# A change to a kernel

A Trainium2 kernel in raw Bass. Each change is traced through the code before it is run; then its result is given, and at the end why.

## The inputs

The reference program's inputs, by name, type and shape:

~~~text
x: float32 [64, 64, 128]
ctx_1024: float32 [64, 64, 128]
mask_BxS2_bk0: bool [64, 64]
L0_attn_params: float32 [16, 36]
L0_attn_Wv: float32 [128, 128]
L0_attn_bv: float32 [128]
L0_attn_Wo: float32 [128, 128]
L0_attn_bo: float32 [128]
L0_xattn_W_Q: float32 [128, 1024]
L0_xattn_W_K: float32 [128, 1024]
L0_xattn_W_V: float32 [128, 1024]
L0_xattn_W_O: float32 [1024, 128]
L0_ffn_Wqkv: float32 [6, 128, 3072]
L0_ffn_q_scale: float32 [6, 64]
L0_ffn_k_scale: float32 [6, 64]
L0_ffn_Wo: float32 [6, 1024, 128]
L0_ffn_ln_g: float32 [6, 128]
L0_ffn_ln_b: float32 [6, 128]
L0_ffn_W1: float32 [6, 128, 682]
L0_ffn_b1: float32 [6, 682]
L0_ffn_W2: float32 [6, 341, 128]
L0_ffn_b2: float32 [6, 128]
~~~

## The kernel

This version passes the check below. Parts that the changes do not touch are left out, as marked.

~~~python
import numpy as np
from contextlib import ExitStack
import concourse.bass as bass
from concourse import mybir
FP32, BF16, I32, U8 = mybir.dt.float32, mybir.dt.bfloat16, mybir.dt.int32, mybir.dt.uint8
ALU = mybir.AluOpType
ACT = mybir.ActivationFunctionType
AX = mybir.AxisListType
BATCH, SEQ, DIM = 64, 64, 128
TILES = BATCH * SEQ // 128
HEADS, PAIRS = 16, 8
HD = 64
SD = DIM // HEADS
DEPTH, WINDOW = 6, 32
INNER = HEADS * HD
FF = int(DIM * 4 * 2 / 3)
FF_CHUNKS = [(c * 128, min(128, FF - c * 128)) for c in range(3)]
MASKED = -1.0e37
RSQRT_MAGIC = float(0x5F3759DF)
EPS = 1e-5
class Names:
    pass
def at_least(eng, sem, value):
    if not isinstance(value, int) or value > 0:
        eng.wait_ge(sem, value)
def hold(eng, held):
    eng.sem_inc(held, 1)
def capped(value, most):
    return min(value, most) if isinstance(value, int) else value
def flat(ap):
    return ap.rearrange("p a b -> p (a b)")
def build(nc, x, ctx_in, mask, params, wvT, bv, woT_a, bo, wq, wk, wv, wo_x, wqkv, q_scale, k_scale, wo,
          ln_gT, ln_bT, w1, b1T, w2, b2, c_ident, c_shift, c_causal, c_rot, c_heads8, out):
    es = ExitStack()
    with es:
        def sb(name, shape, dt=FP32):
            return es.enter_context(nc.sbuf_tensor(name, shape, dt))
        def sem(name):
            return es.enter_context(nc.semaphore(name))
        m = Names()
        m.x, m.ctx_in, m.mask, m.params, m.wvT, m.bv = x, ctx_in, mask, params, wvT, bv
        m.woT_a, m.bo, m.wq, m.wk, m.wv, m.wo_x = woT_a, bo, wq, wk, wv, wo_x
        m.wqkv, m.q_scale, m.k_scale, m.wo, m.ln_gT, m.ln_bT = wqkv, q_scale, k_scale, wo, ln_gT, ln_bT
        m.w1, m.b1T, m.w2, m.b2, m.c_ident, m.c_shift = w1, b1T, w2, b2, c_ident, c_shift
        m.c_causal, m.c_rot, m.c_heads8, m.out = c_causal, c_rot, c_heads8, out
        m.X = sb("X", [128, TILES, DIM])
        m.Y = sb("Y", [128, TILES, DIM])
        m.WA = sb("WA", [128, 2, 2 * INNER])
        m.WV = sb("WV", [128, INNER])
        m.WO = sb("WO", [128, 2, PAIRS * DIM])
        m.W1 = sb("W1", [128, 2 * FF])
        m.W2 = sb("W2", [128, 2, 3 * DIM])
        m.ident = sb("ident", [128, 128])
        m.identb = sb("identb", [128, 128], BF16)
        m.causalb = sb("causalb", [128, 512], BF16)
        m.rot = sb("rot", [128, 2, 2, HD])
        m.tables = sb("tables", [128, DEPTH, 2, 2, 2, HD // 2])
        m.heads8 = sb("heads8", [128, HEADS])
        m.gcol = sb("gcol", [128, DEPTH])
        m.bcol = sb("bcol", [128, DEPTH])
        m.b1col = sb("b1col", [128, 2, 3, DEPTH])
        m.ones = sb("ones", [1, 128])
# ... lines 63 to 68 stand in the diff
        m.rstd_in = sb("rstd_in", [128, 2])
        m.nmr_in = sb("nmr_in", [128, 2])
        m.borow = sb("borow", [1, DIM])
        m.tril = sb("tril", [128, SD])
        m.trilbd = sb("trilbd", [128, 128])
        m.trilT = sb("trilT", [128, 128])
        m.wqk = sb("wqk", [128, 128])
        m.wvT_sb = sb("wvT_sb", [128, 128])
        m.woT_sb = sb("woT_sb", [128, 128])
        m.mask8 = sb("mask8", [128, BATCH * SEQ // 4], I32)
        m.maskb = sb("maskb", [128, BATCH * SEQ], BF16)
        m.ctx_sb = sb("ctx_sb", [128, 4, DIM])
        m.ystat = sb("ystat", [128, 2, DIM])
        m.xcT = sb("xcT", [128, 2, 256])
        m.sq = sb("sq", [128, 2, 1024])
        m.ss = sb("ss", [128, 2, 32])
        m.ssm = sb("ssm", [128, 2, 32])
        m.bits = sb("bits", [128, 2, 32], I32)
        m.seed = sb("seed", [128, 2, 32], I32)
        m.rn = sb("rn", [128, 4, 32])
        m.rn_a = sb("rn_a", [128, 32])
        m.rn_b = sb("rn_b", [128, 32])
        m.R = sb("R", [128, 2, 2, 1024])
        m.qT = sb("qT", [128, 2, 1024])
        m.kT = sb("kT", [128, 2, 1024])
        m.V = sb("V", [128, 4, 1024])
        m.P = sb("P", [128, 2, 1024])
        m.mx = sb("mx", [128, 16])
        m.PT = sb("PT", [128, 2, 1024])
        m.row_sum = sb("row_sum", [128, 16])
        m.inv_sum = sb("inv_sum", [128, 2, 16])
        m.OT = sb("OT", [128, 2, 1024])
        m.ys = sb("ys", [128, 2, DIM])
        m.stats = sb("stats", [128, 6])
        m.mv = sb("mv", [128, 2, 2])
        m.vare = sb("vare", [128, 1])
        m.rstd = sb("rstd", [128, 2])
        m.nmr = sb("nmr", [128, 2])
        m.xn = sb("xn", [128, 2, DIM])
        m.xnT = sb("xnT", [128, 2, 128])
        m.G = sb("G", [128, 2, 3, 128])
        m.H = sb("H", [128, 2, 3, 128])
        m.spare = sb("spare", [128, 1])
        m.psum = es.enter_context(nc.psum_tensor("bank", [128, 4096], FP32))
        m.bank = [m.psum[:, n * 512:(n + 1) * 512] for n in range(8)]
        m.self_V = flat(m.sq[:, :, :])[:, 0:576].rearrange("p (t b c n) -> p t b c n", t=4, b=2, n=SD + 1)
        m.self_xm = m.OT[:, :, 0:512].rearrange("p t (b n) -> p t b n", b=2)
        m.self_tT = m.xnT[:, :, :]
        m.xsT, m.ctxT = m.xcT[:, :, 0:128], m.xcT[:, :, 128:256]
        m.cross_wv = m.V[:, 3, :]
        m.scales = flat(m.kT[:, :, :])[:, 0:4 * DEPTH * HD].rearrange("p (n s l d) -> p n s l d", n=2, s=2, l=DEPTH)
# ... lines 120 to 125 stand in the diff
        m.late_loads = late_loads(m)
        m.sync, m.tensor, m.scalar, m.vector, m.gpsimd = [], [], [], [], []
        setup(nc, sem, m)
        self_attention(nc, sem, m)
        cross_attention(nc, sem, m)
        local(nc, sem, m)
        with nc.Block() as block:
            @block.sync
            def _(sp):
                for stage in m.sync:
                    stage(sp)
            @block.tensor
            def _(pe):
                for stage in m.tensor:
                    stage(pe)
            @block.scalar
            def _(act):
                for stage in m.scalar:
                    stage(act)
            @block.vector
            def _(dve):
                for stage in m.vector:
                    stage(dve)
            @block.gpsimd
            def _(pool):
                for stage in m.gpsimd:
                    stage(pool)
def late_loads(m):
    loads = [
        (m.causal, m.c_causal), (m.rot[:, :, :, :], m.c_rot), (m.gcol[:, :], m.ln_gT), (m.bcol[:, :], m.ln_bT),
        (m.mask8[:, :], m.mask.to_broadcast([128, BATCH * SEQ // 4])),
    ]
    for side in range(2):
        for c, (at, rows) in enumerate(FF_CHUNKS):
            loads.append((m.b1col[0:rows, side, c, :], m.b1T[side * FF + at:side * FF + at + rows, :]))
    half = HD // 2
    for n, s in enumerate((m.q_scale, m.k_scale)):
        wide = s.rearrange("l (a d) -> a l d", a=1)
        loads.append((m.scales[:, n, 0, :, :], wide.to_broadcast([128, DEPTH, HD])))
        for to, frm in ((0, half), (half, 0)):
            loads.append((m.scales[:, n, 1, :, to:to + half],
                          wide[:, :, frm:frm + half].to_broadcast([128, DEPTH, half])))
    return loads
def setup(nc, sem, m):
    early, zeroed, tril_in = sem("setup_early"), sem("setup_zeroed"), sem("setup_tril_in")
    made, turned, copied = sem("setup_made"), sem("setup_turned"), sem("setup_copied")
    x_tiles = m.x.rearrange("(t b) s d -> (b s) t d", b=2)
    first = [(m.ident[:, :], m.c_ident), (m.heads8[:, :], m.c_heads8), (m.wvT_sb[:, :], m.wvT), (m.woT_sb[:, :], m.woT_a),
             (m.bvcol[:, :], m.bv.rearrange("o p -> p o")), (m.borow[:, :], m.bo)]
    @m.sync.append
    def _(sp):
        sp.dma_start(m.X[:, 0:8, :], x_tiles[:, 0:8, :]).then_inc(m.x_in[0], 16)
        sp.wait_ge(zeroed, 1)
        for i in range(SD):
            off = i * (i + 1) // 2
            sp.dma_start(m.tril[i:128:SD, 0:i + 1], m.params[:, off:off + i + 1],
# ... lines 182 to 189 stand in the diff
        pool.memset(m.self_V, 1.0)
        pool.memset(m.ystat[:, :, :], 0.0)
        pool.memset(m.ys[:, :, :], 0.0)
    @m.vector.append
    def _(dve):
        dve.wait_ge(early, 16 * len(first))
        dve.wait_ge(tril_in, 16 * SD)
        dve.tensor_tensor(m.trilbd[:, :].rearrange("p (h j) -> p h j", j=SD),
                          m.tril[:, :].unsqueeze(1).to_broadcast([128, HEADS, SD]),
# ... lines 199 to 205 stand in the diff
        pe.transpose(m.bank[0][:, 0:128], m.trilbd[:, :], m.ident[:, :]).then_inc(turned, 1)
# ... lines 207 to 212 stand in the diff
            act.dma_start(dst, src, allow_slow_non_contiguous=True).then_inc(early, 16)
        act.wait_ge(turned, 1)
# ... lines 215 to 220 stand in the diff
    sp.dma_start(m.WV[:, :], m.wqkv[l, :, 2 * INNER:3 * INNER]).then_inc(m.w_v, 16)
def load_output_weights(sp, m, l, par):
    sp.dma_start(m.WO[:, par, :].rearrange("p (c n) -> p c n", n=DIM),
                 m.wo[l, :, :].rearrange("(c p) n -> p c n", p=128)).then_inc(m.w_out, 16)
def load_first_ff(sp, m, l):
    sp.dma_start(m.W1[:, :], m.w1[l, :, :]).then_inc(m.w_1, 16)
def load_second_ff(sp, m, l, par):
    at, rows = FF_CHUNKS[2]
    sp.dma_start(m.W2[:, par, 0:2 * DIM].rearrange("p (c n) -> p c n", n=DIM),
                 m.w2[l, 0:at, :].rearrange("(c p) n -> p c n", p=128)).then_inc(m.w_2, 16)
    sp.dma_start(m.W2[0:rows, par, 2 * DIM:3 * DIM], m.w2[l, at:FF, :]).then_inc(m.w_2, 16)
    sp.dma_start(m.W2[rows:rows + 1, par, 2 * DIM:3 * DIM], m.b2[l:l + 1, :]).then_inc(m.w_2, 16)
def self_attention(nc, sem, m):
    N = TILES
    b = m.bank
    V_BANK, OUT, TURNED_IN, SCORE_SIDE, O_TURNED = b[6], b[7], b[5], b[7], b[6]
    PT_BANK = (b[4], b[5])
    s_all = m.psum[:, 0:2048].rearrange("p (g c) -> p g c", c=512)[:, :, 0:256].rearrange("p g (j k) -> p g j k", k=SEQ)
    o_all = m.psum[:, 2048:3072].rearrange("p (e c) -> p e c", c=512)[:, :, 0:72].rearrange("p e (c n) -> p e c n", n=SD + 1)
    s = Names()
    s.stats_in, s.var_in, s.vare_in, s.pow_in = (sem("self_stats_in"), sem("self_var_in"), sem("self_vare_in"),
                                                 sem("self_pow_in"))
    s.rstd_in, s.x0 = sem("self_rstd_in"), sem("self_x0")
    s.x_turned, s.x_copied, s.masked = sem("self_x_turned"), sem("self_x_copied"), sem("self_masked")
    s.side, s.side_copied, s.v, s.v_copied = sem("self_side"), sem("self_side_copied"), sem("self_v"), sem("self_v_copied")
    s.scores, s.mx, s.less, s.probs = sem("self_scores"), sem("self_mx"), sem("self_less"), sem("self_probs")
    s.p_turned, s.p_copied = sem("self_p_turned"), sem("self_p_copied")
# ... lines 248 to 254 stand in the diff
    def _(sp):
        x_tiles = m.x.rearrange("(t b) s d -> (b s) t d", b=2)
        for c in range(1, 4):
            sp.dma_start(m.X[:, 8 * c:8 * c + 8, :], x_tiles[:, 8 * c:8 * c + 8, :]).then_inc(m.x_in[c], 16)
        for dst, src in m.late_loads:
            sp.dma_start(dst, src).then_inc(m.late_in, 16)
        for dst, w in ((m.WA[:, 1, 0:INNER], m.wq), (m.WA[:, 1, INNER:2 * INNER], m.wk), (m.cross_wv, m.wv)):
            sp.dma_start(dst, w).then_inc(m.cross_w, 16)
        sp.dma_start(m.WO[:, 1, :].rearrange("p (c n) -> p c n", n=DIM),
                     m.wo_x.rearrange("(c p) n -> p c n", p=128)).then_inc(m.cross_w, 16)
        for c in range(4):
            load_input_weights(sp, m, 0, 0, c)
        load_value_weights(sp, m, 0)
        load_output_weights(sp, m, 0, 0)
        load_first_ff(sp, m, 0)
        load_second_ff(sp, m, 0, 0)
    @m.tensor.append
    def _(pe):
        mm = nc.tensor.matmul
        def turned(dst, src):
            return nc.tensor.transpose(dst, src, m.ident[:, :])
        def head_outputs(t):
            if exists(t):
                pe.wait_ge(s.p_copied, 2 * t + 2)
                pe.wait_ge(s.v_copied, t + 1)
                for c in range(PAIRS):
                    for e, bb in ((0, 0), (1, 1), (0, 1), (1, 0)):
                        rows, q = slice(64 * e, 64 * e + 64), slice(64 * bb, 64 * bb + 64)
                        at = c * 128 + bb * 64
                        last = mm(o_all[q, e, c, :], m.PT[rows, t % 2, at:at + 64], m.self_V[rows, t % 4, bb, c, :],
                                  start=True, stop=True)
                        if c == PAIRS - 1 and (e, bb) in ((0, 1), (1, 0)):
                            last.then_inc(s.o, 1)
        def scores(t):
            if exists(t):
                pe.wait_ge(s.side_copied, t + 1)
                pe.wait_ge(s.masked, t + 1)
                at_least(pe, s.less, t)
                for bb in range(2):
                    for g in range(4):
                        rows = slice(32 * g, 32 * g + 32)
                        last = mm(b[g][64 * bb:64 * bb + 64, 0:256], m.self_tT[rows, t % 2, bb * 64:bb * 64 + 64],
                                  m.self_xm[rows, t % 2, bb, :], start=True, stop=True)
                        if bb == 1:
                            last.then_inc(s.scores, 1)
        def outputs_turned(t):
            if exists(t):
                pe.wait_ge(s.normal, t + 1)
                pe.wait_ge(s.v_copied, min(t + 3, N))
                turned(O_TURNED[:, 0:128], m.G[:, t % 2, 0, :]).then_inc(s.o_turned, 1)
        def inputs_turned(t):
            if exists(t):
                pe.wait_ge(s.x0, t + 1)
                turned(TURNED_IN[:, 0:128], m.xn[:, t % 2, :]).then_inc(s.x_turned, 1)
        def probs_turned(t, j):
            if exists(t):
                pe.wait_ge(s.probs, t + 1)
                for n in range(4):
                    at = j * 512 + n * 128
                    last = turned(PT_BANK[j][:, n * 128:(n + 1) * 128], m.P[:, t % 2, at:at + 128])
                last.then_inc(s.p_turned, 1)
        def score_side(t):
            if exists(t):
                pe.wait_ge(s.x_copied, t + 1)
                at_least(pe, s.y1, t - 3)
                mm(SCORE_SIDE[:, 0:128], m.wqk[:, :], m.xsT[:, t % 2, :], start=True, stop=True).then_inc(s.side, 1)
        def values(t):
            if exists(t):
                at_least(pe, s.o_copied, t - 2)
                at_least(pe, s.v_copied, t)
                cols = m.wvT_sb[:, :].rearrange("p (c e d) -> p e c d", e=2, d=SD)
                for bb in range(2):
                    for e in range(2):
                        last = mm(V_BANK[64 * e:64 * e + 64, bb * 64:bb * 64 + 64], m.xsT[:, t % 2, bb * 64:bb * 64 + 64],
                                  cols[:, e, :, :], start=True, stop=True)
                last.then_inc(s.v, 1)
        def out_projection(t):
            if exists(t):
                pe.wait_ge(s.o_copied, t + 1)
# ... lines 334 to 341 stand in the diff
            outputs_turned(i - 3)
            inputs_turned(i)
            probs_turned(i - 2, 0)
            score_side(i)
            probs_turned(i - 2, 1)
            values(i)
            out_projection(i - 3)
    @m.scalar.append
    def _(act):
        def copy(dst, src):
            return nc.scalar.activation(dst, src, ACT.Copy)
        def values_out(t):
            if exists(t):
                act.wait_ge(s.v, t + 1)
                copy(m.self_V[:, t % 4, :, :, 0:SD].rearrange("p b c d -> p (b c) d"),
                     V_BANK[:, 0:128].rearrange("p (n d) -> p n d", d=SD)).then_inc(s.v_copied, 1)
        def exponents(t):
            if exists(t):
                act.wait_ge(s.less, t + 1)
                nc.scalar.activation(m.P[:, t % 2, :], m.P[:, t % 2, :], ACT.Exp, scale=SD ** -0.5).then_inc(s.probs, 1)
        def input_normalised(t):
            if exists(t):
                act.wait_ge(s.rstd_in, t + 1)
                nc.scalar.activation(m.xn[:, t % 2, :], m.X[:, t, :], ACT.Identity, scale=m.rstd_in[:, t % 2:t % 2 + 1],
                                     bias=m.nmr_in[:, t % 2:t % 2 + 1]).then_inc(s.x0, 1)
        def outputs_out(t):
            if exists(t):
                act.wait_ge(s.o_turned, t + 1)
                copy(m.G[:, t % 2, 1, :], O_TURNED[:, 0:128]).then_inc(s.o_copied, 1)
        def inputs_out(t):
            if exists(t):
                act.wait_ge(s.x_turned, t + 1)
                copy(m.xsT[:, t % 2, :], TURNED_IN[:, 0:128]).then_inc(s.x_copied, 1)
        def normalised(t):
            if exists(t):
                act.wait_ge(s.rstd, t + 1)
                nc.scalar.activation(m.Y[:, t, :], m.X[:, t, :], ACT.Identity, scale=m.rstd[:, t % 2:t % 2 + 1],
                                     bias=m.nmr[:, t % 2:t % 2 + 1]).then_inc(s.xn, 1)
        def score_side_out(t):
            if exists(t):
                act.wait_ge(s.side, t + 1)
                copy(m.self_tT[:, t % 2, :], SCORE_SIDE[:, 0:128]).then_inc(s.side_copied, 1)
        def probs_out(t, j):
            if exists(t):
                act.wait_ge(s.p_turned, 2 * t + j + 1)
                copy(m.PT[:, t % 2, j * 512:(j + 1) * 512], PT_BANK[j][:, :]).then_inc(s.p_copied, 1)
        for i in range(N + 4):
            values_out(i - 1)
            exponents(i - 2)
            input_normalised(i)
            outputs_out(i - 3)
            inputs_out(i)
            normalised(i - 4)
            score_side_out(i)
            probs_out(i - 2, 0)
            probs_out(i - 2, 1)
    @m.vector.append
    def _(dve):
        tt = nc.vector.tensor_tensor
        def input_statistics(t):
            if exists(t):
                if t % 8 == 0:
                    dve.wait_ge(m.x_in[t // 8], 16)
                at_least(dve, s.x0, t - 1)
                at_least(dve, s.var_in, t)
                nc.vector.bn_stats(m.stats_in[:, :], m.X[:, t, :]).then_inc(s.stats_in, 1)
                dve.wait_ge(s.stats_in, t + 1)
                nc.vector.bn_aggr(m.mv_in[:, t % 2, :], m.stats_in[:, :]).then_inc(s.var_in, 1)
# ... lines 410 to 415 stand in the diff
                at_least(dve, s.var, t)
                dve.wait_ge(s.y1, t + 1)
                nc.vector.bn_stats(m.stats[:, :], x).then_inc(s.stats, 1)
                dve.wait_ge(s.stats, t + 1)
                nc.vector.bn_aggr(m.mv[:, t % 2, :], m.stats[:, :]).then_inc(s.var, 1)
        def outputs_normal(t):
            if exists(t):
                inv = m.inv_sum[:, 0, :].rearrange("p (e c) -> p e c", e=2)
                dve.wait_ge(s.o, 2 * t + 2)
                nc.vector.reciprocal(inv, o_all[:, :, :, SD]).then_inc(s.inverse, 1)
                dve.wait_ge(s.inverse, t + 1)
                tt(m.G[:, t % 2, 0, :].rearrange("p (c e d) -> p e c d", e=2, d=SD), o_all[:, :, :, 0:SD],
                   inv.unsqueeze(3).to_broadcast([128, 2, PAIRS, SD]), ALU.mult).then_inc(s.normal, 1)
        def less_maximum(t):
            if exists(t):
                mx = m.mx[:, :].rearrange("p (g j) -> p g j", j=4)
                dve.wait_ge(s.scores, 4 * t + 4)
                nc.vector.tensor_reduce(mx, s_all, AX.X, ALU.max).then_inc(s.mx, 1)
                dve.wait_ge(s.mx, t + 1)
                tt(m.P[:, t % 2, :].rearrange("p (g j k) -> p g j k", j=4, k=SEQ), s_all,
                   mx.unsqueeze(3).to_broadcast([128, 4, 4, SEQ]), ALU.subtract).then_inc(s.less, 1)
        def constants_made(i):
            if i == 0:
                dve.wait_ge(m.late_in, 16 * len(m.late_loads))
                dve.tensor_copy(m.identb[:, :], m.ident[:, :])
                dve.tensor_copy(m.causalb[:, :], m.causal)
            elif 1 <= i < 5:
                words = slice((i - 1) * 256, i * 256)
                dve.tensor_scalar(m.maskb[:, (i - 1) * 1024:i * 1024], m.mask8[:, words].bitcast(U8), MASKED, None,
                                  ALU.mult)
            elif 5 <= i < 13:
                n, frm, s = (i - 5) // 4, (i - 5) // 2 % 2, (i - 5) % 2
                to = frm if s == 0 else 1 - frm
                at = slice(to * HD // 2, (to + 1) * HD // 2)
                tt(m.tables[:, :, n, frm, s, :], m.scales[:, n, s, :, at],
                   m.rot[:, n, s, at].unsqueeze(1).to_broadcast([128, DEPTH, HD // 2]), ALU.mult)
        for i in range(N + 5):
            input_statistics(i)
            constants_made(i - 10)
            added(i - 4)
            outputs_normal(i - 3)
            less_maximum(i - 1)
    @m.gpsimd.append
    def _(pool):
        tt = nc.gpsimd.tensor_tensor
        def input_deviation(t):
            if exists(t):
                one = slice(t % 2, t % 2 + 1)
                pool.wait_ge(s.var_in, t + 1)
                nc.gpsimd.tensor_scalar(m.vare[:, :], m.mv_in[:, t % 2, 1:2], EPS, None, ALU.add).then_inc(s.vare_in, 1)
                pool.wait_ge(s.vare_in, t + 1)
                tt(m.rstd_in[:, one], m.vare[:, :], m.minus_half[:, :], ALU.pow).then_inc(s.pow_in, 1)
                pool.wait_ge(s.pow_in, t + 1)
                nc.gpsimd.tensor_scalar(m.nmr_in[:, one], m.mv_in[:, t % 2, 0:1], m.rstd_in[:, one], -1.0,
                                        ALU.mult, ALU.mult).then_inc(s.rstd_in, 1)
        def deviation(t):
            if exists(t):
                one = slice(t % 2, t % 2 + 1)
                pool.wait_ge(s.var, t + 1)
                nc.gpsimd.tensor_scalar(m.vare[:, :], m.mv[:, t % 2, 1:2], EPS, None, ALU.add).then_inc(s.vare, 1)
                at_least(pool, s.xn, t - 1)
                pool.wait_ge(s.vare, t + 1)
                tt(m.rstd[:, one], m.vare[:, :], m.minus_half[:, :], ALU.pow).then_inc(s.pow, 1)
                pool.wait_ge(s.pow, t + 1)
                nc.gpsimd.tensor_scalar(m.nmr[:, one], m.mv[:, t % 2, 0:1], m.rstd[:, one], -1.0, ALU.mult, ALU.mult)\
                    .then_inc(s.rstd, 1)
        def inputs_masked(t):
            if exists(t):
                pool.wait_ge(s.x_copied, t + 1)
                x = m.xsT[:, t % 2, :].rearrange("p (b k) -> p b k", k=SEQ)
# ... lines 486 to 495 stand in the diff
    S_BANK, QT_BANK, KT_BANK = (b[0], b[3]), (b[1], b[2]), (b[0], b[3])
    V_BANK, PT_BANK, PV_BANK = (b[5], b[1]), (b[6], b[7]), (b[2], b[4])
    OUT, TURNED_IN = b[7], b[4]
    WQ, WK, WV, WO = m.WA[:, 1, 0:INNER], m.WA[:, 1, INNER:2 * INNER], m.cross_wv, m.WO[:, 1, :]
    def pair(name):
        return [sem(f"cross_{name}_0"), sem(f"cross_{name}_1")]
    s = Names()
    s.ctx = [sem(f"cross_ctx_{n}") for n in range(4)]
    s.x_turned, s.x_copied = sem("cross_x_turned"), sem("cross_x_copied")
    s.q, s.q_copied, s.k, s.k_copied = pair("q"), pair("q_copied"), pair("k"), pair("k_copied")
    s.v, s.v_copied = pair("v"), pair("v_copied")
    s.scores, s.mx, s.less, s.probs = sem("cross_scores"), pair("mx"), pair("less"), pair("probs")
    s.row_sum, s.inverse, s.normal = pair("row_sum"), pair("inverse"), pair("normal")
    s.p_turned, s.p_copied = pair("p_turned"), pair("p_copied")
    s.o, s.o_copied, s.wo, s.y1 = sem("cross_o"), pair("o_copied"), sem("cross_wo"), sem("cross_y1")
    s.stats, s.var, s.vare, s.pow = sem("cross_stats"), sem("cross_var"), sem("cross_vare"), sem("cross_pow")
    s.rstd, s.xn = sem("cross_rstd"), sem("cross_xn")
    def exists(t):
        return 0 <= t < N
    @m.sync.append
    def _(sp):
        ctx_tiles = m.ctx_in.rearrange("(t b) s d -> t (b s) d", b=2)
        for t in range(N):
            at_least(sp, s.x_turned, t - 3)
            sp.dma_start(m.ctx_sb[:, t % 4, :], ctx_tiles[t, :, :]).then_inc(s.ctx[t % 4], 16)
    @m.tensor.append
    def _(pe):
        mm = nc.tensor.matmul
        def turned(dst, src):
            return nc.tensor.transpose(dst, src, m.ident[:, :])
        def inputs_turned(t):
            if exists(t):
                at_least(pe, s.o_copied[1], t - 1)
                turned(TURNED_IN[:, 0:128], m.Y[:, t, :])
                pe.wait_ge(s.ctx[t % 4], 16 * (t // 4) + 16)
                turned(TURNED_IN[:, 128:256], m.ctx_sb[:, t % 4, :]).then_inc(s.x_turned, 1)
        def out_projection(t):
            if exists(t):
                pe.wait_ge(s.o_copied[0], t + 1)
                pe.wait_ge(s.o_copied[1], t + 1)
                for c in range(PAIRS):
                    at = (c % 2) * 512 + c // 2 * 128
                    last = mm(OUT[:, 0:128], m.OT[:, t % 2, at:at + 128], WO[:, c * 128:(c + 1) * 128],
                              start=(c == 0), stop=(c == PAIRS - 1))
                last.then_inc(s.wo, 1)
        def queries(t, j):
            if exists(t):
                pe.wait_ge(s.x_copied, t + 1)
# ... lines 544 to 547 left out
                for n in range(4):
                    at = j * 512 + n * 128
                    last = mm(QT_BANK[j][:, n * 128:(n + 1) * 128], WQ[:, at:at + 128], m.xsT[:, t % 2, :],
                              start=True, stop=True)
                last.then_inc(s.q[j], 1)
        def keys(t, j):
            if exists(t):
                at_least(pe, s.less[j], t)
                for n in range(4):
                    at = j * 512 + n * 128
                    last = mm(KT_BANK[j][:, n * 128:(n + 1) * 128], WK[:, at:at + 128], m.ctxT[:, t % 2, :],
                              start=True, stop=True)
                last.then_inc(s.k[j], 1)
        def probs_turned(t, j):
            if exists(t):
# ... lines 563 to 565 left out
                for n in range(4):
                    at = j * 512 + n * 128
                    last = turned(PT_BANK[j][:, n * 128:(n + 1) * 128], m.P[:, t % 2, at:at + 128])
                last.then_inc(s.p_turned[j], 1)
        def scores(t):
            if exists(t):
# ... lines 572 to 577 left out
                for a, bb in crossed:
                    half, seq = slice(64 * a, 64 * a + 64), 2 * t + bb
                    row = m.maskb[half, seq * SEQ:(seq + 1) * SEQ]
                    mm(S_BANK[a][64 * bb:64 * bb + 64, :], m.identb[half, half],
                       row.unsqueeze(1).to_broadcast([64, PAIRS, SEQ]), start=True, stop=False)
                for hp in range(PAIRS):
                    for a, bb in crossed:
                        head, at = slice(64 * a, 64 * a + 64), hp * 128 + bb * 64
                        last = mm(S_BANK[a][64 * bb:64 * bb + 64, hp * 64:(hp + 1) * 64], m.qT[head, t % 2, at:at + 64],
# ... lines 587 to 589 left out
        def head_outputs(t):
            if exists(t):
# ... lines 592 to 594 left out
                for j in range(4):
                    for bb in range(2):
                        for e, a in ((0, 0), (1, 1), (0, 1), (1, 0)):
                            rows, head = slice(64 * e, 64 * e + 64), slice(64 * a, 64 * a + 64)
                            vals, probs = bb * 512 + j * 128 + a * 64, (4 * a + j) * 128 + bb * 64
                            last = mm(PV_BANK[e][head, j * 128 + bb * 64:j * 128 + bb * 64 + 64],
# ... lines 601 to 604 left out
        def values(t, bb):
            if exists(t):
                cols = WV.rearrange("p (j e n) -> p e j n", e=2, n=128)
                for e in range(2):
                    last = mm(V_BANK[bb][64 * e:64 * e + 64, :], m.ctxT[:, t % 2, bb * 64:bb * 64 + 64],
# ... lines 610 to 625 left out
    def _(act):
        def copy(dst, src):
            return nc.scalar.activation(dst, src, ACT.Copy)
# ... lines 629 to 657 left out
        def normalised(t):
            if exists(t):
                act.wait_ge(s.rstd, t + 1)
                nc.scalar.activation(m.Y[:, t, :], m.X[:, t, :], ACT.Identity, scale=m.rstd[:, t % 2:t % 2 + 1],
                                     bias=m.nmr[:, t % 2:t % 2 + 1]).then_inc(s.xn, 1)
# ... lines 663 to 678 left out
    def _(dve):
        tt = nc.vector.tensor_tensor
        def by_head(ap):
            return ap.rearrange("p (n k) -> p n k", k=SEQ)
        def less_maximum(t, a):
            if exists(t):
                mx = m.mx[:, 8 * a:8 * a + 8]
                dve.wait_ge(s.scores, 2 * t + 2)
                nc.vector.tensor_reduce(mx, by_head(S_BANK[a][:, :]), AX.X, ALU.max).then_inc(s.mx[a], 1)
                dve.wait_ge(s.mx[a], t + 1)
                tt(by_head(m.P[:, t % 2, a * 512:(a + 1) * 512]), by_head(S_BANK[a][:, :]),
                   mx.unsqueeze(2).to_broadcast([128, 8, SEQ]), ALU.subtract).then_inc(s.less[a], 1)
        def inverse_sums(t, a):
            if exists(t):
                row_sum = m.row_sum[:, 8 * a:8 * a + 8]
                dve.wait_ge(s.probs[a], t + 1)
                nc.vector.tensor_reduce(row_sum, by_head(m.P[:, t % 2, a * 512:(a + 1) * 512]), AX.X, ALU.add)\
# ... lines 696 to 698 left out
        def added(t):
            if exists(t):
                dve.wait_ge(s.wo, t + 1)
                x = m.X[:, t, :]
                tt(x, x, OUT[:, 0:128], ALU.add).then_inc(s.y1, 1)
                at_least(dve, s.rstd, t - 1)
# ... lines 705 to 715 left out
    def _(pool):
        tt = nc.gpsimd.tensor_tensor
        def probs_scaled(t, a):
            if exists(t):
                pool.wait_ge(s.inverse[a], t + 1)
                part = m.P[:, t % 2, a * 512:(a + 1) * 512].rearrange("p (n k) -> p n k", k=SEQ)
                tt(part, part, m.inv_sum[:, t % 2, 8 * a:8 * a + 8].unsqueeze(2).to_broadcast([128, 8, SEQ]),
                   ALU.mult).then_inc(s.normal[a], 1)
        def inverse_deviation(t):
            if exists(t):
                one = slice(t % 2, t % 2 + 1)
                pool.wait_ge(s.var, t + 1)
                nc.gpsimd.tensor_scalar(m.vare[:, :], m.mv[:, t % 2, 1:2], EPS, None, ALU.add).then_inc(s.vare, 1)
                at_least(pool, s.xn, t - 1)
                pool.wait_ge(s.vare, t + 1)
                tt(m.rstd[:, one], m.vare[:, :], m.minus_half[:, :], ALU.pow).then_inc(s.pow, 1)
                pool.wait_ge(s.pow, t + 1)
                nc.gpsimd.tensor_scalar(m.nmr[:, one], m.mv[:, t % 2, 0:1], m.rstd[:, one], -1.0, ALU.mult, ALU.mult)\
                    .then_inc(s.rstd, 1)
# ... lines 735 to 743 left out
        self.sem, self.order = sem, order
    def upto(self, part, tiles):
        return len(self.order) * (tiles - 1) + self.order.index(part) + 1 if tiles > 0 else 0
def local(nc, sem, m):
    N = TILES * DEPTH
    b = m.bank
    QK_BANK = {(QUERIES, 0): 6, (QUERIES, 1): 5, (KEYS, 0): 7, (KEYS, 1): 1}
    TURNED_IN, TURNED_OUT = b[6], b[5]
    KT_BANK, QT_BANK, V_BANK = (b[2], b[4]), (b[0], b[3]), (b[2], b[5])
    S_BANK, PT_BANK, PV_BANK = (b[0], b[7]), (b[6], b[5]), (b[4], b[6])
    OUT, FF_BANK, FF_OUT = b[4], (b[2], b[1], b[3]), b[3]
# ... lines 755 to 770 left out
    s.o, s.o_copied, s.wo, s.y1 = sem("local_o"), counted("o_copied", 1, 0), sem("local_wo"), sem("local_y1")
    s.stats, s.var, s.vare, s.pow, s.rstd = (sem("local_stats"), sem("local_var"), sem("local_vare"), sem("local_pow"),
                                             sem("local_rstd"))
    s.xn, s.xn_turned, s.xn_copied = sem("local_xn"), sem("local_xn_turned"), sem("local_xn_copied")
    s.ff, s.gelu, s.h, s.w2, s.y = sem("local_ff"), sem("local_gelu"), sem("local_h"), sem("local_w2"), sem("local_y")
    s.final, s.stored = sem("local_final"), sem("local_stored")
    def exists(t):
        return 0 <= t < N
# ... lines 779 to 784 left out
    def _(sp):
# ... lines 786 to 795 left out
        def ff_input(t):
            if exists(t):
                sp.wait_ge(s.y1, t + 1)
                at_least(sp, s.xn, t - 1)
                shifted(m.ys, s.ys[t % 2], t)
        def store(n):
            if n > 0 and n % STORED == 0:
                part = slice(n - STORED, n)
                sp.wait_ge(s.final, n)
                sp.dma_start(out[:, part, :], m.X[:, part, :]).then_inc(s.stored, 16)
        def weights(i):
# ... lines 807 to 811 left out
            if l + 1 < DEPTH:
# ... lines 813 to 815 left out
                if n == 8:
                    at_least(sp, s.wo, first)
# ... lines 818 to 833 left out
    def _(pe):
        mm = nc.tensor.matmul
        def turned(dst, src):
            return nc.tensor.transpose(dst, src, m.ident[:, :])
        def input_turned(t):
            if exists(t):
                pe.wait_ge(s.ystat[t % 2], 48 * (t // 2) + 48)
                at_least(pe, s.p_copied.sem, s.p_copied.upto(0, t - 3))
                turned(TURNED_IN[:, 0:128], m.ystat[:, t % 2, :]).then_inc(s.x_turned, 1)
        def ff_out(t):
            if exists(t):
# ... lines 845 to 848 left out
                for c, (_, rows) in enumerate(FF_CHUNKS):
                    n = rows + (c == 2)
                    last = mm(FF_OUT[:, 0:128], m.H[0:n, t % 2, c, :], w2[0:n, c * 128:(c + 1) * 128],
                              start=(c == 0), stop=(c == 2))
                last.then_inc(s.w2, 1)
        def heads_in(t, n, half):
            base = n * INNER
            cols = m.WA[:, layer(t) % 2, base:base + INNER].rearrange("p (h z d) -> p z h d", z=2, d=32)
            mm(b[QK_BANK[n, half]][:, :], m.xsT[:, t % 2, :], cols[:, half, :, :], start=True, stop=True)\
# ... lines 858 to 871 left out
        def keys_turned(t, j):
            if exists(t):
                pe.wait_ge(s.k_scaled.sem, s.k_scaled.upto(j, t + 1))
                for n in range(4):
                    at = j * 512 + n * 128
                    last = turned(KT_BANK[j][:, n * 128:(n + 1) * 128], m.R[:, KEYS, 0, at:at + 128])
                last.then_inc(s.k_turned.sem, 1)
        def queries_turned(t, j):
            if exists(t):
# ... lines 881 to 885 left out
                for n in range(4):
                    at = j * 512 + n * 128
                    last = turned(QT_BANK[j][:, n * 128:(n + 1) * 128], m.R[:, QUERIES, 0, at:at + 128])
                last.then_inc(s.q_turned.sem, 1)
        def values(t, bb):
            if exists(t):
# ... lines 892 to 899 left out
                for e in range(2):
                    last = mm(V_BANK[bb][64 * e:64 * e + 64, :], m.xsT[:, t % 2, bb * 64:bb * 64 + 64],
                              cols[:, e, :, :], start=True, stop=True)
                last.then_inc(s.v.sem, 1)
        def scores(t):
            if exists(t):
# ... lines 906 to 911 left out
                for a, bb in crossed:
                    half = slice(64 * a, 64 * a + 64)
                    mm(S_BANK[a][64 * bb:64 * bb + 64, :], m.identb[half, half], m.causalb[half, :],
                       start=True, stop=False)
                for hp in range(PAIRS):
                    for a, bb in crossed:
                        head, at = slice(64 * a, 64 * a + 64), hp * 128 + bb * 64
                        last = mm(S_BANK[a][64 * bb:64 * bb + 64, hp * 64:(hp + 1) * 64], m.qT[head, t % 2, at:at + 64],
# ... lines 920 to 922 left out
        def probs_turned(t, j):
            if exists(t):
# ... lines 925 to 931 left out
                for n in range(4):
                    at = j * 512 + n * 128
                    last = turned(PT_BANK[j][:, n * 128:(n + 1) * 128], m.P[:, t % 2, at:at + 128])
                last.then_inc(s.p_turned.sem, 1)
        def ff_in(t):
            if exists(t):
# ... lines 938 to 943 left out
                for c, (at, rows) in enumerate(FF_CHUNKS):
                    for side, off in ((0, FF), (1, 0)):
                        last = mm(FF_BANK[c][0:rows, side * 128:(side + 1) * 128], m.W1[:, off + at:off + at + rows],
                                  m.xnT[:, t % 2, :], start=True, stop=True)
                    last.then_inc(s.ff, 1)
        def head_outputs(t):
            if exists(t):
# ... lines 951 to 955 left out
                for j in range(4):
                    for bb in range(2):
                        for e, a in ((0, 0), (1, 1), (0, 1), (1, 0)):
                            keys, head = slice(64 * e, 64 * e + 64), slice(64 * a, 64 * a + 64)
                            vals, probs = bb * 512 + j * 128 + a * 64, (4 * a + j) * 128 + bb * 64
                            last = mm(PV_BANK[e][head, j * 128 + bb * 64:j * 128 + bb * 64 + 64],
# ... lines 962 to 965 left out
        def out_projection(t):
            if exists(t):
                pe.wait_ge(s.o_copied.sem, s.o_copied.upto(0, t + 1))
                pe.wait_ge(m.w_out, 16 * layer(t) + 16)
                wo = m.WO[:, layer(t) % 2, :]
                for c in range(PAIRS):
                    at = (c % 2) * 512 + c // 2 * 128
                    last = mm(OUT[:, 0:128], m.OT[:, t % 2, at:at + 128], wo[:, c * 128:(c + 1) * 128],
                              start=(c == 0), stop=(c == PAIRS - 1))
                last.then_inc(s.wo, 1)
        def normal_turned(t):
            if exists(t):
                pe.wait_ge(s.xn, t + 1)
                pe.wait_ge(s.rotated.sem, s.rotated.upto((QUERIES, 1), min(t + 7, N)))
                turned(TURNED_OUT[:, 0:128], m.xn[:, t % 2, :]).then_inc(s.xn_turned, 1)
# ... lines 981 to 1001 left out
    def _(act):
        def copy(dst, src):
            return nc.scalar.activation(dst, src, ACT.Copy)
# ... lines 1005 to 1040 left out
        def normalised(t):
            if exists(t):
                act.wait_ge(s.rstd, t + 1)
                nc.scalar.activation(m.xn[:, t % 2, :], m.ys[:, t % 2, :], ACT.Identity,
                                     scale=m.rstd[:, t % 2:t % 2 + 1], bias=m.nmr[:, t % 2:t % 2 + 1]).then_inc(s.xn, 1)
# ... lines 1046 to 1053 left out
        def gates(t):
            if exists(t):
                for c, (_, rows) in enumerate(FF_CHUNKS):
                    act.wait_ge(s.ff, 3 * t + c + 1)
                    nc.scalar.activation(m.G[0:rows, t % 2, c, :], FF_BANK[c][0:rows, 0:128], ACT.Gelu,
# ... lines 1059 to 1083 left out
    def _(dve):
        tt = nc.vector.tensor_tensor
        def attention_added(t):
            if exists(t):
                dve.wait_ge(s.wo, t + 1)
                y = tile_of(m.Y, t)
                tt(y, y, OUT[:, 0:128], ALU.add).then_inc(s.y1, 1)
        def ff_added(t):
            if exists(t):
                dve.wait_ge(s.w2, t + 1)
                y = tile_of(m.Y, t)
                tt(y, y, FF_OUT[:, 0:128], ALU.add).then_inc(s.y, 1)
                if layer(t) == DEPTH - 1:
                    x = tile_of(m.X, t)
                    dve.wait_ge(s.y, t + 1)
                    tt(x, x, y, ALU.add).then_inc(s.final, 1)
        def rotary(t, n, half):
            if exists(t):
# ... lines 1102 to 1111 left out
                tt(both, src.unsqueeze(1).to_broadcast([128, 2, 16, 32]), tab.unsqueeze(2).to_broadcast([128, 2, 16, 32]),
# ... lines 1113 to 1119 left out
        def squares_summed(t, n):
            if exists(t):
                dve.wait_ge(s.squared.sem, s.squared.upto((n, 1 - n), t + 1))
                nc.vector.tensor_reduce(m.ss[:, t % 2, 16 * n:16 * n + 16],
                                        m.sq[:, n, :].rearrange("p (h d) -> p h d", d=HD), AX.X, ALU.add)\
                    .then_inc(s.summed.sem, 1)
        def seeded(t):
            if exists(t):
# ... lines 1128 to 1133 left out
                nc.vector.tensor_scalar(m.seed[:, t % 2, :], bits, -1.0, RSQRT_MAGIC, ALU.mult, ALU.add)\
# ... lines 1135 to 1137 left out
        def maximum(t, a):
            if exists(t):
                dve.wait_ge(s.scores, 2 * t + 2)
                nc.vector.tensor_reduce(m.mx[:, 8 * a:8 * a + 8], by_head(S_BANK[a][:, :]), AX.X, ALU.max)\
                    .then_inc(s.mx.sem, 1)
        def less_maximum(t, a):
            if exists(t):
# ... lines 1145 to 1147 left out
                tt(by_head(m.P[:, t % 2, a * 512:(a + 1) * 512]), by_head(S_BANK[a][:, :]),
                   m.mx[:, 8 * a:8 * a + 8].unsqueeze(2).to_broadcast([128, 8, SEQ]), ALU.subtract).then_inc(s.less.sem, 1)
        def row_sums(t, a):
            if exists(t):
                dve.wait_ge(s.probs.sem, s.probs.upto(a, t + 1))
                nc.vector.tensor_reduce(m.row_sum[:, 8 * a:8 * a + 8], by_head(m.P[:, t % 2, a * 512:(a + 1) * 512]),
                                        AX.X, ALU.add).then_inc(s.row_sum.sem, 1)
# ... lines 1155 to 1159 left out
        def gated(t):
            if exists(t):
                for c, (_, rows) in enumerate(FF_CHUNKS):
                    dve.wait_ge(s.gelu, 3 * t + c + 1)
                    nc.vector.scalar_tensor_tensor(
                        out=m.H[0:rows, t % 2, c, :], in0=FF_BANK[c][0:rows, 128:256],
                        scalar=m.b1col[0:rows, 0, c, layer(t):layer(t) + 1],
                        in1=m.G[0:rows, t % 2, c, :], op0=ALU.add, op1=ALU.mult).then_inc(s.h, 1)
# ... lines 1168 to 1188 left out
    def _(pool):
        tt = nc.gpsimd.tensor_tensor
# ... lines 1191 to 1194 left out
        def queries_added(t):
            if exists(t):
                pool.wait_ge(s.rotated.sem, s.rotated.upto((QUERIES, 1), t + 1))
                pool.dma_start(m.R[:, QUERIES, 0, :], m.R[:, QUERIES, 1, :], accum_op=ALU.add).then_inc(s.q_added, 16)
        def keys_added(t):
            if exists(t):
                pool.wait_ge(s.rotated.sem, s.rotated.upto((KEYS, 1), t + 1))
                pool.dma_start(m.R[:, KEYS, 0, :], m.R[:, KEYS, 1, :], accum_op=ALU.add).then_inc(s.k_added, 16)
        def keys_scaled(t, j):
            if exists(t):
# ... lines 1205 to 1208 left out
                tt(part, part, wide(m.rn[:, t % 4, 16 + 8 * j:24 + 8 * j]), ALU.mult).then_inc(s.k_scaled.sem, 1)
        def scores_scaled(t, a):
            if exists(t):
                pool.wait_ge(s.less.sem, s.less.upto(a, t + 1))
                part = by_head(m.P[:, t % 2, a * 512:(a + 1) * 512])
                tt(part, part, wide(m.rn[:, t % 4, a:16:2]), ALU.mult).then_inc(s.scaled.sem, 1)
        def probs_scaled(t, a):
            if exists(t):
                pool.wait_ge(s.inverse.sem, s.inverse.upto(a, t + 1))
                part = by_head(m.P[:, t % 2, a * 512:(a + 1) * 512])
                tt(part, part, wide(m.inv_sum[:, t % 2, 8 * a:8 * a + 8]), ALU.mult).then_inc(s.normal.sem, 1)
        def inverse_deviation(t):
            if exists(t):
                one = slice(t % 2, t % 2 + 1)
                pool.wait_ge(s.var, t + 1)
                nc.gpsimd.tensor_scalar(m.vare[:, :], m.mv[:, t % 2, 1:2], EPS, None, ALU.add).then_inc(s.vare, 1)
                pool.wait_ge(s.vare, t + 1)
                tt(m.rstd[:, one], m.vare[:, :], m.minus_half[:, :], ALU.pow).then_inc(s.pow, 1)
                pool.wait_ge(s.pow, t + 1)
                nc.gpsimd.tensor_scalar(m.nmr[:, one], m.mv[:, t % 2, 0:1], m.rstd[:, one], -1.0, ALU.mult, ALU.mult)\
                    .then_inc(s.rstd, 1)
        def inverse_lengths(t):
            if exists(t):
                pool.wait_ge(s.seed, 3 * t + 3)
                y = m.seed[:, t % 2, :].bitcast(FP32)
                for step in range(3):
# ... lines 1235 to 1237 left out
                    tt(m.rn_a[:, :], y, y, ALU.mult).then_inc(s.lengths, 1)
                    pool.wait_ge(s.lengths, done + 1)
                    tt(m.rn_b[:, :], m.rn_a[:, :], m.ssm[:, t % 2, :], ALU.mult).then_inc(s.lengths, 1)
                    pool.wait_ge(s.lengths, done + 2)
                    nc.gpsimd.tensor_scalar(m.rn_a[:, :], m.rn_b[:, :], -0.5, 1.5, ALU.mult, ALU.add)\
                        .then_inc(s.lengths, 1)
                    pool.wait_ge(s.lengths, done + 3)
                    tt(m.rn[:, t % 4, :], y, m.rn_a[:, :], ALU.mult).then_inc(s.lengths, 1)
# ... lines 1246 to 1278 left out
def kernel(**inputs):
# ... lines 1280 to 1282 left out
    arrays = dict(
# ... lines 1284 to 1287 left out
        wqkv=a["L0_ffn_Wqkv"], q_scale=a["L0_ffn_q_scale"], k_scale=a["L0_ffn_k_scale"], wo=a["L0_ffn_Wo"],
# ... lines 1289 to 1296 left out
    aps.append(nc.dram_tensor("out_0", (BATCH, SEQ, DIM), FP32, kind="ExternalOutput").ap())
# ... lines 1298 to 1300 left out
~~~

## The check

Each version is built for the chip and then run in the instruction-level simulator with its race detector on. The run must end, and the outputs must be finite and agree with the reference within bounds. A version can fail by a data race, a semaphore race, a deadlock, NaN or inf, wrong values, a read of memory that it has not written, or a refusal by the build. The simulator fills memory that was never written with NaN and refuses most reads of bytes that still belong to an earlier tile.

## Change 1, to the kernel above

~~~diff
--- before.py
+++ after.py
@@ -63,6 +63,7 @@
         m.minus_half = sb("minus_half", [128, 1])
         m.bvcol = sb("bvcol", [DIM, 1])
         m.bias_row = sb("bias_row", [1, DIM])
+        m.bias_rows = sb("bias_rows", [128, DIM])
         m.head_in4 = sb("head_in4", [128, 4])
         m.stats_in = sb("stats_in", [128, 6])
         m.mv_in = sb("mv_in", [128, 2, 2])
@@ -120,6 +121,7 @@
         m.causal = m.qT[:, 0, 0:512]
         m.x_in = [sem(f"x_in_{n}") for n in range(4)]
         m.late_in = sem("late_in")
+        m.bias_made, m.bias_copied = sem("bias_made"), sem("bias_copied")
         m.cross_w = sem("cross_weights")
         m.w_in, m.w_v, m.w_out = sem("local_w_in"), sem("local_w_v"), sem("local_w_out")
         m.w_1, m.w_2 = sem("local_w_1"), sem("local_w_2")
@@ -182,8 +184,8 @@
                          allow_slow_non_contiguous=True).then_inc(tril_in, 16)
     @m.gpsimd.append
     def _(pool):
+        pool.memset(m.ones[:, :], 1.0)
         pool.memset(m.tril[:, :], 0.0).then_inc(zeroed, 1)
-        pool.memset(m.ones[:, :], 1.0)
         pool.memset(m.minus_half[:, :], -0.5)
         pool.memset(m.spare[:, :], 0.0)
         pool.memset(m.H[:, :, :, :], 1.0)
@@ -199,7 +201,7 @@
                           m.heads8[:, :].unsqueeze(2).to_broadcast([128, HEADS, SD]), ALU.mult).then_inc(made, 1)
         dve.tensor_reduce(m.head_in4[:, :], m.heads8[:, :].rearrange("p (g j) -> p j g", j=4), AX.X, ALU.add)
         dve.wait_ge(turned, 2)
-        dve.tensor_tensor(m.bias_row[:, :], m.borow[:, :], m.bank[2][0:1, 0:128], ALU.add)
+        dve.tensor_tensor(m.bias_row[:, :], m.borow[:, :], m.bank[2][0:1, 0:128], ALU.add).then_inc(m.bias_made, 1)
     @m.tensor.append
     def _(pe):
         pe.wait_ge(made, 1)
@@ -207,6 +209,8 @@
         pe.matmul(m.bank[2][0:1, 0:128], m.bvcol[:, :], m.woT_sb[:, :], start=True, stop=True).then_inc(turned, 1)
         pe.wait_ge(copied, 1)
         pe.matmul(m.bank[1][:, 0:128], m.trilT[:, :], m.trilT[:, :], start=True, stop=True).then_inc(turned, 1)
+        pe.wait_ge(m.bias_made, 1)
+        pe.matmul(m.bank[3][:, 0:128], m.ones[:, :], m.bias_row[:, :], start=True, stop=True).then_inc(turned, 1)
     @m.scalar.append
     def _(act):
         for dst, src in first:
@@ -215,6 +219,8 @@
         act.activation(m.trilT[:, :], m.bank[0][:, 0:128], ACT.Copy).then_inc(copied, 1)
         act.wait_ge(turned, 3)
         act.activation(m.wqk[:, :], m.bank[1][:, 0:128], ACT.Copy)
+        act.wait_ge(turned, 4)
+        act.activation(m.bias_rows[:, :], m.bank[3][:, 0:128], ACT.Copy).then_inc(m.bias_copied, 1)
 def load_input_weights(sp, m, l, par, c):
     sp.dma_start(m.WA[:, par, c * 512:(c + 1) * 512], m.wqkv[l, :, c * 512:(c + 1) * 512]).then_inc(m.w_in, 16)
 def load_value_weights(sp, m, l):
@@ -248,7 +254,7 @@
     s.o, s.inverse, s.normal = sem("self_o"), sem("self_inverse"), sem("self_normal")
     s.o_turned, s.o_copied, s.wo, s.y1 = sem("self_o_turned"), sem("self_o_copied"), sem("self_wo"), sem("self_y1")
     s.stats, s.var, s.vare, s.pow = sem("self_stats"), sem("self_var"), sem("self_vare"), sem("self_pow")
-    s.rstd, s.xn = sem("self_rstd"), sem("self_xn")
+    s.rstd, s.xn, s.biased = sem("self_rstd"), sem("self_xn"), sem("self_biased")
     def exists(t):
         return 0 <= t < N
     @m.sync.append
@@ -334,8 +340,7 @@
                 pe.wait_ge(s.side_copied, min(t + 4, N))
                 if t + 3 >= N:
                     pe.wait_ge(s.y1, t)
-                mm(OUT[:, 0:128], m.G[:, t % 2, 1, :], m.woT_sb[:, :], start=True, stop=False)
-                mm(OUT[:, 0:128], m.ones[:, :], m.bias_row[:, :], start=False, stop=True).then_inc(s.wo, 1)
+                mm(OUT[:, 0:128], m.G[:, t % 2, 1, :], m.woT_sb[:, :], start=True, stop=True).then_inc(s.wo, 1)
         for i in range(N + 3):
             head_outputs(i - 3)
             scores(i - 1)
@@ -410,6 +415,7 @@
         def added(t):
             if exists(t):
                 dve.wait_ge(s.wo, t + 1)
+                dve.wait_ge(s.biased, t + 1)
                 x = m.X[:, t, :]
                 tt(x, x, OUT[:, 0:128], ALU.add).then_inc(s.y1, 1)
                 at_least(dve, s.rstd, t - 1)
@@ -486,10 +492,17 @@
                 tt(m.self_xm[:, t % 2, :, :].rearrange("p b (j k) -> p b j k", k=SEQ),
                    x.unsqueeze(2).to_broadcast([128, 2, 4, SEQ]),
                    m.head_in4[:, :].unsqueeze(1).unsqueeze(3).to_broadcast([128, 2, 4, SEQ]), ALU.mult).then_inc(s.masked, 1)
+        def biased(t):
+            if exists(t):
+                if t == 0:
+                    pool.wait_ge(m.bias_copied, 1)
+                pool.wait_ge(s.x0, t + 1)
+                tt(m.X[:, t, :], m.X[:, t, :], m.bias_rows[:, :], ALU.add).then_inc(s.biased, 1)
         for i in range(N + 4):
             input_deviation(i)
             deviation(i - 4)
             inputs_masked(i)
+            biased(i)
 def cross_attention(nc, sem, m):
     N = TILES
     b = m.bank
~~~

### Trace

1. Hunks in order.
 - New SBUF `m.bias_rows` [128, 128] fp32.
 - New semaphores `m.bias_made`, `m.bias_copied`.
 - Pool setup: memset of `m.ones` moves ahead of the `m.tril` memset that increments `zeroed`.
 - DVE setup: the `bias_row` add increments `bias_made`.
 - PE setup: waits `bias_made`, then a matmul of `ones` and `bias_row` into bank 3 columns 0:128, fourth increment of `turned`.
 - ACT setup: waits `turned` 4, copies bank 3 to `bias_rows`, increments `bias_copied`.
 - New semaphore `s.biased`.
 - PE `out_projection`: the second matmul goes; the first takes `stop=True` and the `s.wo` increment.
 - DVE `added`: extra wait `s.biased >= t + 1`.
 - Pool: `biased(t)` adds `bias_rows` into `m.X[:, t, :]`, last in each trip.

2. Space and shapes. `bias_rows` costs 512 bytes per partition. The large tensors sum as follows: X, Y, WA, R, V at 16384 each give 81920; WO, maskb, sq, qT, kT, P, PT, OT at 8192 each give 65536; WV and mask8 give 8192; W1, W2 and tables give 11944; G and H give 6144. That is 173736, and the remaining small ones are about 15 KB. The Trainium skill's SBUF page leaves about 208 KiB usable, so the margin is wide. Three more semaphores join 17 in the shared and setup part, 32 in self attention and about 46 in cross attention; the local ones are partly left out.

3. Is `ones` written before PE reads it? The new reader is `pe.matmul(m.bank[3][:, 0:128], m.ones[:, :], m.bias_row[:, :], ...)`. The chain back is: `bias_made` from DVE; DVE earlier waited `tril_in` at 16*SD = 128; those DMAs were issued after `sp.wait_ge(zeroed, 1)`; `zeroed` is raised by the tril memset, and the ones memset now stands before it on Pool. The GPSIMD text warns that consecutive Pool instructions are no barrier between the Q7 cores. `ones` is [1, 128], so its bytes lie on partition 0, which belongs to core 0. Core 0 takes its share of the tril memset after its share of the ones memset, and the tril memset completes only when all eight cores have finished. Hence `zeroed = 1` implies that `ones` has landed. In the old order the increment would not have covered it; the move supplies exactly this edge.

4. Does the setup order close a cycle? PE: transpose raises `turned` to 1, matmul into bank 2 to 2, wait `copied`, matmul into bank 1 to 3, wait `bias_made`, matmul into bank 3 to 4. ACT: waits 1, raises `copied`, waits 3, copies `wqk`, waits 4. DVE: waits `turned` 2, which needs nothing from the new lines, then raises `bias_made`. Each wait looks back to a line already reachable; no cycle. `turned` is raised by PE alone, and matmuls complete in program order, so value 4 means the bank 3 product. DVE's `turned >= 2` is met only by the first two PE increments, still ahead of the new one.

5. Operand legality. `ones` as stationary has K = 1 and 128 columns; `bias_row` as moving has K = 1 and 128 columns; both start at partition 0 and the output is 128 fp32 columns within one bank. `start=True` clears bank 3's bits and overwrites. ACT reads PSUM and writes SBUF, legal. Pool's new `tensor_tensor` touches only SBUF, on partitions 0 to 127 in all operands; no PSUM.

6. Bank 3 hand-over. `s_all` covers banks 0 to 3, and `scores(0)` writes `b[3][..., 0:256]`, overlapping columns 0:128. Could it run while ACT still reads bank 3? `scores(0)` has `pe.wait_ge(s.side_copied, t + 1)`, that is 1. `side_copied` is raised by an ACT copy that comes after the `bias_rows` copy in ACT's stream, which the Trainium skill's PSUM page calls strict FIFO. There is a tighter chain too: side(0) needs `x_copied`, ACT's `inputs_out(0)`, several ACT instructions later. The read is behind. While PE writes bank 3 in setup, ACT can be reading bank 1 for `wqk`, a different bank, and DVE has already finished bank 2, since `bias_made` fired on completion. Before `scores(0)` PE touches banks 5, 7 and 6 only. No conflict.

7. In-place write of X by Pool. Who else touches X[:, t, :] in self attention?
 - The load: `x_in[t // 8]` is waited by DVE before `bn_stats`, and `x0` follows through `var_in` and `rstd_in`.
 - `input_statistics(t)` reads X; its end is behind `var_in`, so behind `x0 = t + 1`.
 - `input_normalised(t)` on ACT reads X and raises `s.x0`; Pool waits `s.x0 >= t + 1`. So the un-biased tile is what gets normalised, as before.
 - `added(t)` reads and writes X; it waits `s.biased >= t + 1`.
 - `normalised(t)` on ACT reads X after `s.rstd`, behind `added`.
 Trip 0: `x0` = 1, Pool writes tile 0, `biased` = 1, DVE's `added(0)` at DVE trip 4 passes. Trip 15: waits 16, raises to 16. Trip 31: waits 32, raises to 32; `added(31)` waits 32. No increment is missing. DMAs of later chunks target other tiles of X.

8. `bias_rows` ordering: Pool waits `bias_copied >= 1` only at t = 0; later Pool reads are behind that wait in the same stream, and the tensor is never written again. That closes.

9. Could the Pool wait stall the pipeline? Pool trip i: `input_deviation(i)`, `deviation(i - 4)`, `inputs_masked(i)`, `biased(i)`. `inputs_masked(i)` waits `x_copied >= i + 1`, which needs PE's `inputs_turned(i)`, which waits `x0 >= i + 1`. So `biased(i)`'s own wait is met on arrival. `added(t)` needs Pool trip t, run at DVE trip t + 4. Pool trip t needs `deviation(t - 4)`, whose `s.var` comes from `added(t - 4)`, DVE trip t, which needs Pool trip t - 4. Indices fall strictly; no cycle. In the last trips, 32 to 35, `biased` does not exist and only `deviation(28..31)` runs.

10. `out_projection`. The one matmul starts and stops its own group, and `s.wo` is raised once per tile as before. Its printed waits remain: `s.o_copied`, `side_copied`, and `s.y1` at the tail. OUT shares bank 7 with `SCORE_SIDE`, whose reuse is held by `at_least(pe, s.y1, t - 3)`; `y1` is still raised by the add that reads OUT, so the later wait only delays release. Does that delay deadlock? `side(t)` needs `y1 >= t - 3`, thus `added(t - 4)`, thus `biased(t - 4)`, already earlier in Pool's stream.

11. Values. Formerly X + (G·woT + 1·bias_row); now (X + bias) + G·woT with bias_rows[p, n] = 1·bias_row[n]. Only fp32 rounding order differs. The bias enters each tile once. Later stages see the same X and the same Y.

12. Weighing. The riskiest new access is Pool's in-place add on `m.X[:, t, :]` between ACT's normalising read and DVE's residual add; `pool.wait_ge(s.x0, t + 1)` closes one side and `dve.wait_ge(s.biased, t + 1)` the other. The second is `ones`, closed by moving its memset before the one that raises `zeroed`. Bank 3 is closed by `side_copied` behind ACT's queue. No fault stands, so the forecast is a pass; the residual doubt is in unseen lines of the local stage.

Verdict before the run: it passes the check (chance of passing: 93 in 100).

### Result

The version passed the check. It also gave the right result on a Trainium2 chip.

## Why change 1 passed

A near version failed with a data race:

~~~text
RaceCondition: Single-core race (core 0)
READ(ones) without proper synchronization with prior op WRITE(ones) which is Pool instruction #6, but this READ is only synchronized with Pool instructions through #5.
Prior Instruction I-59730 :  PL Memset out=[dt.float32@ones_set:[[128, 1], [1, 128]]] mode=Const constant=1065353216 
Current Instruction I-2149 :  PE Matmult wait:S[bias_made]>=1 out=[dt.float32@bank_set+1536:[[4096, 128], [1, 128]]] in=[dt.float32@bias_row_set:[[128, 1], [1, 128]], dt.float32@ones_set:[[128, 1], [1, 128]]] start_tensor_calc=True stop_tensor_calc=True tile_size=(32, 128) tile_position=(0, 0)  update:S[setup_turned]++1
~~~

From that version to this one:

~~~diff
--- before.py
+++ after.py
@@ -185,6 +185,6 @@
     @m.gpsimd.append
     def _(pool):
+        pool.memset(m.ones[:, :], 1.0)
         pool.memset(m.tril[:, :], 0.0).then_inc(zeroed, 1)
-        pool.memset(m.ones[:, :], 1.0)
         pool.memset(m.minus_half[:, :], -0.5)
         pool.memset(m.spare[:, :], 0.0)
~~~

The weakest place is the new PE matmul into bank 3, which reads `m.ones`. Its only new wait is `pe.wait_ge(m.bias_made, 1)`, and that reaches back to Pool through DVE's `dve.wait_ge(tril_in, 16 * SD)`, the tril DMAs, `sp.wait_ge(zeroed, 1)`, and so the tril memset's increment.

The rule, from the message, is that a reader is synchronized only with Pool instructions up to the one its semaphore chain reaches. In the near version the ones memset follows `pool.memset(m.tril[:, :], 0.0).then_inc(zeroed, 1)`. The message therefore reports the write as Pool instruction #6 and the read covered only through #5. It names the pair: I-59730, the memset, and I-2149, the matmul waiting on `bias_made`. Here `pool.memset(m.ones[:, :], 1.0)` stands first, so `zeroed` covers it. The GPSIMD page supports this on the chip: both memsets start at partition 0, core 0 does its share of ones first, and the tril memset completes only when all eight cores have finished.

The other new hand-overs each have a wait: Pool's add to X has `s.x0` before and `s.biased` after, `bias_rows` has `bias_copied`, and bank 3 returns to `scores(0)` behind `side_copied`.

The trace in hindsight. The forecast was right. Step 3 decided it: it traced `ones` back to `zeroed` and said of the old order that "the increment would not have covered it", which the near version's message confirms. Step 2 is false where it says "the remaining small ones are about 15 KB": the printed small tensors come to 18096 bytes with `bias_rows`. Added to 173736 that gives 191832 bytes of about 208 KiB, so its conclusion stands. The other numbers recount correctly. The pass settles, for the checker, step 12's doubt about the unseen local stage; the chip run gave the right result as well.

To carry over. When a new reader on another engine relies on an existing semaphore chain, find which producer instruction carries the increment, and, where it and the write being read are both compute instructions, check that the write stands at or before it in that engine's order, as with the two Pool memsets here.
